# Gated cross-attention followed by a top-1 routed expert feed-forward layer

A Trainium2 kernel in raw Bass, and a series of changes to it. Each change is traced through the code, then its result is given.

The kernel processes 2048 rows as 16 tiles of 128. Each tile is normalised, projected to queries, attended over 77 context rows, projected back, added to the residual and routed to one of eight experts, with the tile stages staggered over one software-pipelined loop. Each finished row, 520 floats wide, goes to the DRAM buffer `scratch`; ranks computed by matmul then sort the rows into 23 expert slots, and a second loop gathers each slot, runs the two expert matmuls with weights held in SBUF, and scatters the result to `out`. `Queues` keeps one instruction list and one counting semaphore per engine, while loads use one semaphore each and the row, gather and output transfers rotate over a few. `emit` issues a wait only when the engine has not already waited for an equal or higher value, and many setup buffers are views of tensors that the loops later reuse.

## The inputs

The reference program's inputs, by name, type and shape:

~~~text
x: float32 [2, 1024, 256]
ctx_1024: float32 [2, 77, 256]
mask_BxS2_bf0: bool [2, 77]
g_xattn: float32 [1]
g_ffn: float32 [1]
L0_xattn_wq: float32 [256, 256]
L0_xattn_bq: float32 [256]
L0_xattn_wk: float32 [256, 256]
L0_xattn_bk: float32 [256]
L0_xattn_wv: float32 [256, 256]
L0_xattn_bv: float32 [256]
L0_xattn_wo: float32 [256, 256]
L0_xattn_bo: float32 [256]
L0_ffn_Wr: float32 [256, 8]
L0_ffn_br: float32 [8]
L0_ffn_ln_g: float32 [256]
L0_ffn_ln_b: float32 [256]
L0_ffn_W1: float32 [8, 256, 1024]
L0_ffn_b1: float32 [8, 1024]
L0_ffn_W2: float32 [8, 1024, 256]
L0_ffn_b2: float32 [8, 256]
~~~

## The kernel

This version passes the check below.

~~~python
from contextlib import ExitStack
import concourse.bass as bass
from concourse import mybir
F32 = mybir.dt.float32
BF16 = mybir.dt.bfloat16
I32 = mybir.dt.int32
U8 = mybir.dt.uint8
ALU = mybir.AluOpType
ACT = mybir.ActivationFunctionType
AX = mybir.AxisListType
B, S, D = 2, 1024, 256
H, DH = 16, 16
LK = 77
E, F = 8, 1024
T = B * S
NT = T // 128
TPB = NT // B
NS = NT + E - 1
NC = 10
HK = H * LK
PW = 520
NEG = -1.0e30
EPS = 1e-5
CONST_COLS = [
    ("ident", 128), ("bdm", 8), ("causal", LK),
    ("w8", 8), ("w8m", 8), ("k128", 24), ("tri8", 64), ("iota23", NS), ("iota128", 128),
    ("pcol", 1), ("t1", NT), ("mhalf", 1),
]
CONST_AT = {}
_at = 0
for _n, _w in CONST_COLS:
    CONST_AT[_n] = (_at, _at + _w)
    _at += _w
CONST_W = _at
def chunk_head(c):
    return min((128 * c) // LK, H - 3)
class Queues:
    def __init__(self, sems):
        self.sems = sems
        self.items = {k: [] for k in sems}
        self.count = {k: 0 for k in sems}
    def put(self, eng, fn, *waits, inc=True):
        self.items[eng].append((fn, [w for w in waits if w is not None], inc))
        if inc:
            self.count[eng] += 1
        return (self.sems[eng], self.count[eng])
    def emit(self, name, eng):
        passed = {}
        for fn, waits, inc in self.items[name]:
            need = {}
            for sem, v in waits:
                if passed.get(id(sem), 0) < v and need.get(id(sem), (None, 0))[1] < v:
                    need[id(sem)] = (sem, v)
            for sem, v in need.values():
                eng.wait_ge(sem, v)
                passed[id(sem)] = v
            ins = fn(eng)
            if inc:
                ins.then_inc(self.sems[name], 1)
def flamingo(nc, x, ctx_in, mask, g_x, g_f, wq, bq, wk, bk, wv, bv, wo, bo,
             Wr, br, ln_g, ln_b, W1, b1, W2, b2, consts, sel, out):
    scratch = nc.dram_tensor("rows_dram", [T, PW], F32, kind="Internal").ap()
    x_rows = x.rearrange("b s d -> (b s) d")
    out_rows = out.rearrange("b s d -> (b s) d")
    with ExitStack() as ctx:
        def sb(name, shape, dt=F32):
            return ctx.enter_context(nc.sbuf_tensor(name, shape, dt))
        def sem(name):
            return ctx.enter_context(nc.semaphore(name))
        W1s = sb("W1s", [128, E * 2048])
        W2s = sb("W2s", [128, E * 2048])
        cst = sb("cst", [128, CONST_W])
        xs = sb("xs", [128, NT, D])
        wT = {n: sb(f"{n}T", [128, 2, D]) for n in ("wq", "wo")}
        bcol = sb("bcol", [128, 8])
        bob = sb("bob", [128, D])
        brb = sb("brb", [128, E])
        wrs = sb("wrs", [128, 2, E])
        gx = sb("gx", [128, 2])
        tg = sb("tg", [128, 2])
        maskr = sb("maskr", [128, B * LK], U8)
        valid = sb("valid", [128, B, LK])
        vm = sb("vm", [128, 16])
        pois = sb("pois", [128, 2 * B])
        cz = sb("cz", [128, 2 * B])
        vcol = sb("vcol", [128, B])
        Kbd = sb("Kbd", [128, B, 2, 8 * LK])
        VB = sb("VB", [128, B, NC, 51])
        bias0 = sb("bias0", [128, B, LK], BF16)
        identb = sb("identb", [128, 128], BF16)
        upperb = sb("upperb", [128, 128], BF16)
        onesb = sb("onesb", [128, 128], BF16)
        st = sb("st", [128, 4, 8])
        mv1 = sb("mv1", [128, 4, 4])
        mv2 = sb("mv2", [128, 4, 8])
        xT = sb("xT", [128, 2, 2, 128])
        QT = sb("QT", [128, 2, 2, 128])
        mx = sb("mx", [128, 2, H])
        Pb = sb("Pb", [128, 2, NC * 128])
        PT = sb("PT", [128, 2, NC, 128])
        rden = sb("rden", [128, 2, H])
        On = sb("On", [128, 2, D])
        OT = sb("OT", [128, 2, 2, 128])
        xl = sb("xl", [128, 2, D])
        xlT = sb("xlT", [128, 2, 2, 128])
        xh = sb("xh", [128, 2, D])
        pay = sb("pay", [128, 2, PW])
        Lg = sb("Lg", [128, 2, 4, E])
        oh = sb("oh", [128, NT, E], BF16)
        idxg = sb("idxg", [128, NS], I32)
        idxs = sb("idxs", [128, NS], I32)
        slot_e = sb("slot_e", [128, NS], I32)
        flat = "p c n -> p (c n)"
        pt0, pt1 = PT[:, 0, :, :].rearrange(flat), PT[:, 1, :, :].rearrange(flat)
        selv = Pb[0:LK, 0, :]
        for j, n in enumerate(("wk", "wv")):
            wT[n] = Pb[:, 1, 512 * j:512 * j + 512].rearrange("p (k d) -> p k d", k=2)
        bvb = Pb[:, 1, 1024:1280]
        vnat = pt0[0:LK, 0:B * H * 17].rearrange("p (b h w) -> p b h w", b=B, w=17)
        bmask = pt0[:, 768:768 + NC * 51]
        ctxs = pt1[0:LK, 0:512].rearrange("p (b d) -> p b d", b=B)
        ctxT = pt1[:, 512:820].rearrange("p (k n) -> p k n", k=2)
        KT = pt1[:, 820:1128].rearrange("p (m b k) -> p m b k", m=2, b=B)
        upper = pt1[:, 1128:1256]
        brow = QT[0:8, 0, 0, :]
        vtmp = OT[0:LK, 0, :, :].rearrange("p k n -> p (k n)")
        kflat = Kbd[:, :, :, :].rearrange("p b m n -> p (b m n)")
        zin = kflat[:, 0:3 * PW].rearrange("p (n w) -> p n w", n=3)
        yo = kflat[:, 3 * PW:3 * PW + 2 * D].rearrange("p (n w) -> p n w", n=2)
        b1c = kflat[:, 2100:2100 + 8 * NS].rearrange("p (c s) -> p c s", c=8)
        b1s = xs[0:E, 0:4, :].rearrange("p t d -> p (t d)")
        b2s = xs[0:E, 4, :]
        znT = xlT
        dsp = xh[:, :, :].rearrange("p n d -> p (n d)")
        hA = Pb[:, :, 0:F]
        hT = PT[:, :, 0:8, :]
        def cv(name):
            a, b_ = CONST_AT[name]
            return cst[:, a:b_]
        ident = cv("ident")
        pS = ctx.enter_context(nc.psum_tensor("pS", [128, 4, 512], F32))
        pT = ctx.enter_context(nc.psum_tensor("pT", [128, 2, 512], F32))
        pA = ctx.enter_context(nc.psum_tensor("pA", [128, 512], F32))
        pB = ctx.enter_context(nc.psum_tensor("pB", [128, 512], F32))
        q = Queues({n: sem(f"s_{n}") for n in ("pe", "act", "dve", "pool", "sp")})
        put = q.put
        dsem = {}
        def load(eng, key, dst, src, *waits):
            s = dsem[key] = sem(f"d_{key}")
            put(eng, lambda e: e.dma_start(dst, src).then_inc(s, 16), *waits, inc=False)
            return (s, 16)
        def mm(o, l, r, *waits, start=True, stop=True, inc=True, skip=False):
            return put("pe", lambda e: e.matmul(o, l, r, start=start, stop=stop, skip_group_check=skip),
                       *waits, inc=inc)
        def tr(o, i, *waits, inc=True, idn=None):
            n = i.shape[0]
            idn = ident if idn is None else idn
            return put("pe", lambda e: e.transpose(o, i, idn[0:n, 0:n]), *waits, inc=inc)
        def cp(eng, o, i, *waits):
            if eng == "act":
                return put("act", lambda e: e.activation(o, i, ACT.Copy), *waits)
            return put(eng, lambda e: e.tensor_copy(o, i), *waits)
        def act(o, i, f, *waits, **kw):
            return put("act", lambda e: e.activation(o, i, f, **kw), *waits)
        def ts(eng, o, i, s1, s2, o0, o1, *waits):
            if o1 is None:
                return put(eng, lambda e: e.tensor_scalar(o, i, s1, None, o0), *waits)
            return put(eng, lambda e: e.tensor_scalar(o, i, s1, s2, o0, o1), *waits)
        def tt(eng, o, a, b_, op, *waits):
            return put(eng, lambda e: e.tensor_tensor(o, a, b_, op), *waits)
        def stt(o, a, s, b_, o0, o1, *waits):
            return put("dve", lambda e: e.scalar_tensor_tensor(out=o, in0=a, scalar=s, in1=b_, op0=o0, op1=o1),
                       *waits)
        def red(o, i, op, *waits):
            return put("dve", lambda e: e.tensor_reduce(o, i, AX.X, op), *waits)
        w_nat = {"wq": wq, "wk": wk, "wv": wv, "wo": wo}
        d_cst = load("sp", "cst", cst[:, :], consts)
        wr4 = {"wk": OT[:, :, :, :].rearrange("p a k n -> p a (k n)"), "wv": xl[:, :, :], "wq": On[:, :, :], "wo": pay[:, 0, 0:512].rearrange(
            "p (k d) -> p k d", k=2)}
        d_ctx = load("act", "ctx", ctxs, ctx_in.rearrange("b k d -> k b d"))
        d_w = {}
        for n in ("wk", "wv", "wq", "wo"):
            d_w[n] = load("sp", n, wr4[n], w_nat[n].rearrange("(k p) d -> p k d", p=128))
        d_x = {}
        for c in range(4):
            if c == 1:
                d_sel = load("sp", "sel", selv, sel[0:LK, 0:NC * 128])
                d_bm = load("sp", "bm", bmask, sel[:, NC * 128:NC * 179])
                d_up = load("sp", "up", upper, sel[:, NC * 179:NC * 179 + 128])
            d_x[c] = load("sp", f"x{c}", xs[:, 4 * c:4 * c + 4, :],
                          x_rows[512 * c:512 * c + 512, :].rearrange("(t p) d -> p t d", p=128))
        d_mr = load("act", "mr", maskr[:, :], mask.rearrange("b k -> (b k)").partition_broadcast(128))
        d_gx = load("act", "gx", gx[:, 0:1], g_x.partition_broadcast(128))
        d_gf = load("act", "gf", gx[:, 1:2], g_f.partition_broadcast(128))
        d_bc = {}
        for j, (n, a) in enumerate((("bq", bq), ("bk", bk), ("lng", ln_g), ("lnb", ln_b))):
            d_bc[n] = load("pool", n, brow[2 * j:2 * j + 2, :], a.rearrange("(k p) -> k p", p=128))
        bqc, bkc, lgc, lbc = (bcol[:, 2 * j:2 * j + 2] for j in range(4))
        d_bv = load("act", "bv", bvb, bv.partition_broadcast(128))
        d_bo = load("act", "bo", bob[:, :], bo.partition_broadcast(128))
        d_br = load("act", "br", brb[:, :], br.partition_broadcast(128))
        d_wr = load("act", "wr", wrs[:, :, :], Wr.rearrange("(k p) e -> p k e", p=128))
        d_W1, d_W2 = [], []
        for e_ in range(E):
            d_W1.append(load("sp", f"W1_{e_}", W1s[:, 2048 * e_:2048 * e_ + 2048].rearrange("p (k f) -> p k f", k=2),
                             W1[e_].rearrange("(k p) f -> p k f", p=128)))
            d_W2.append(load("sp", f"W2_{e_}", W2s[:, 2048 * e_:2048 * e_ + 2048].rearrange("p (k f) -> p k f", k=8),
                             W2[e_].rearrange("(k p) f -> p k f", p=128)))
        t_idb = cp("dve", identb[:, :], ident, d_cst)
        t_upb = cp("dve", upperb[:, :], upper, d_up)
        t_one = put("dve", lambda e: e.memset(onesb[:, :], 1.0))
        t_pad = put("dve", lambda e: e.memset(pay[:, :, 513:PW], 0.0))
        t_tg = act(tg[:, :], gx[:, :], ACT.Tanh, d_gx, d_gf)
        t_bo = ts("dve", bob[:, :], bob[:, :], tg[:, 0:1], None, ALU.mult, None, d_bo, t_tg)
        v2 = valid[:, :, :].rearrange("p b k -> p (b k)")
        t_v = ts("dve", v2, maskr[:, :], -1.0, 1.0, ALU.mult, ALU.add, d_mr)
        nb, nall, aall, nbc, rn, oma = (vm[:, 0:2], vm[:, 2:3], vm[:, 3:4], vm[:, 4:6], vm[:, 6:8], vm[:, 8:9])
        t_nb = red(nb, valid[:, :, :], ALU.add, t_v)
        t = tt("dve", nall, nb[:, 0:1], nb[:, 1:2], ALU.add, t_nb)
        t_a = ts("dve", aall, nall, 0.0, None, ALU.is_equal, None, t)
        t_oma = ts("dve", oma, aall, -NEG, NEG, ALU.mult, ALU.add, t_a)
        t = ts("dve", nbc, nb, 1.0, None, ALU.max, None, t_nb)
        t_rn = put("dve", lambda e: e.reciprocal(rn, nbc), t)
        scr = xT[:, :, :, :].rearrange("p a b c -> p (a b c)")
        t_pz = None
        for b in range(B):
            seen = scr[:, 0:LK]
            causal = cv("causal")
            t = stt(seen, causal, 1.0, valid[:, b, :], ALU.is_lt, ALU.mult, d_cst, t_v, t_pz)
            t = red(cz[:, 2 * b:2 * b + 1], seen, ALU.add, t)
            t = tt("dve", cz[:, 2 * b:2 * b + 1], cz[:, 2 * b:2 * b + 1], aall, ALU.add, t, t_a)
            t_c1 = tt("dve", cz[:, 2 * b + 1:2 * b + 2], nb[:, b:b + 1], aall, ALU.add, t_nb)
            inv = scr[:, 80:161]
            t = ts("dve", scr[:, 80:157], valid[:, b, :], -1.0, 1.0, ALU.mult, ALU.add, t, t_v, t_pz)
            t = tt("dve", scr[:, 160:160 + LK], scr[:, 80:157], causal, ALU.max, t)
            t_pz = ts("dve", bias0[:, b, :], scr[:, 160:160 + LK], oma, None, ALU.mult, None, t, t_oma)
        t_bias0 = t_pz
        t = put("dve", lambda e: e.reciprocal(cz[:, :], cz[:, :]), t_c1, t_pz)
        t_pois = ts("dve", pois[:, :], cz[:, :], 0.0, None, ALU.mult, None, t)
        free = {"A": None, "B": None, "S0": None, "S1": None, "T0": None, "T1": None}
        bank = {"A": pA, "B": pB, "S0": pS[:, 0, :], "S1": pS[:, 2, :], "T0": pT[:, 0, :], "T1": pT[:, 1, :]}
        t = tr(pB[:, 0:8], brow, *d_bc.values(), d_cst)
        t_bcol = free["B"] = cp("dve", bcol[:, :], pB[:, 0:8], t)
        for b in range(B):
            t = tr(bank["T0"][0:LK, 128 * b:128 * b + 128], valid[:, b, :], t_v, d_cst, inc=(b == 1))
        t_vc = free["T0"] = ts(
            "dve", vcol[0:LK, :], bank["T0"][0:LK, 0:256].rearrange("p (b n) -> p b n", b=B)[:, :, 0], aall[0:LK, :],
            None, ALU.add, None, t, t_a)
        for b in range(B):
            for k in range(2):
                t = tr(pA[:, 160 * k + LK * b:160 * k + LK * b + LK], ctxs[0:LK, b, 128 * k:128 * k + 128],
                       d_ctx, d_cst, inc=(b == B - 1 and k == 1))
        t_ctxT = cp("act", ctxT, pA[:, 0:320].rearrange("p (k n) -> p k n", k=2)[:, :, 0:B * LK], t)
        free["A"] = t_ctxT
        t_wT = {}
        for n, bk_ in (("wk", "T0"), ("wv", "T1"), ("wq", "T0"), ("wo", "T1")):
            for k in range(2):
                for m in range(2):
                    t = tr(bank[bk_][:, 256 * k + 128 * m:256 * k + 128 * m + 128],
                           wr4[n][:, m, 128 * k:128 * k + 128], d_w[n], free[bk_], d_cst, inc=(k == 1 and m == 1))
            dst, src = wT[n][:, :, :].rearrange("p k d -> p (k d)"), bank[bk_]
            if n == "wo":
                t_wT[n] = ts("dve", dst, src[:, :], tg[:, 0:1], None, ALU.mult, None, t, t_tg)
            else:
                t_wT[n] = cp("act" if n == "wk" else "dve", dst, src[:, :], t)
            free[bk_] = t_wT[n]
        for m in range(2):
            for k in range(2):
                t = mm(pA[:, 160 * m:160 * m + B * LK], wT["wk"][:, k, 128 * m:128 * m + 128], ctxT[:, k, :],
                       t_wT["wk"], t_ctxT, free["A"], start=(k == 0), stop=(k == 1), inc=(m == 1 and k == 1))
        for m in range(2):
            t_k = ts("dve", KT[:, m, :, :].rearrange("p b k -> p (b k)"), pA[:, 160 * m:160 * m + B * LK],
                     bkc[:, m:m + 1], None, ALU.add, None, t, t_bcol)
        free["A"] = t_k
        for b in range(B):
            for k in range(2):
                t = mm(pB[0:LK, 256 * b:256 * b + 256], ctxT[:, k, LK * b:LK * b + LK], wT["wv"][:, k, :],
                       t_wT["wv"], t_ctxT, free["B"], start=(k == 0), stop=(k == 1), inc=(b == 1 and k == 1))
        t1 = t_wT["wk"]
        for b in range(B):
            u = tt("dve", vtmp, pB[0:LK, 256 * b:256 * b + 256], bvb[0:LK, :], ALU.add, t, d_bv, t1)
            free["B"] = u
            t1 = ts("dve", vnat[:, b, :, 0:16], vtmp.rearrange("p (h d) -> p h d", h=H),
                    vcol[0:LK, b:b + 1], None, ALU.mult, None, u, t_vc)
            t2 = cp("dve", vnat[:, b, :, 16:17], vcol[0:LK, b:b + 1].unsqueeze(1).broadcast_to([LK, H, 1]), t_vc)
        t_vb = None
        for b in range(B):
            for c in range(NC):
                h0 = chunk_head(c)
                t = mm(bank[f"T{b}"][:, 51 * c:51 * c + 51], selv[:, 128 * c:128 * c + 128],
                       vnat[:, b, h0:h0 + 3, :], t2, d_sel, free[f"T{b}"], inc=(c == NC - 1))
            t_vb = tt("dve", VB[:, b, :, :].rearrange("p c w -> p (c w)"), bank[f"T{b}"][:, 0:NC * 51], bmask,
                      ALU.mult, t, d_bm)
            free[f"T{b}"] = t_vb
        KV = scr[:, 0:B * LK].rearrange("p (b k) -> p b k", b=B)
        KI = scr[:, 160:160 + B * LK].rearrange("p (b k) -> p b k", b=B)
        t_inv = ts("dve", KI, valid[:, :, :], -1.0, 1.0, ALU.mult, ALU.add, t_v, t_pois)
        t_kbd = None
        for m in range(2):
            t = tt("dve", KV, KT[:, m, :, :], valid[:, :, :], ALU.mult, t_k, t_kbd)
            t = red(vm[:, 10:12], KV, ALU.add, t)
            t = tt("dve", vm[:, 12:14], vm[:, 10:12], rn, ALU.mult, t, t_rn)
            for b in range(B):
                t1 = stt(KT[:, m, b, :], KI[:, b, :], vm[:, 12 + b:13 + b], KV[:, b, :], ALU.mult, ALU.add, t, t_inv)
                t_kbd = tt("dve", Kbd[:, b, m, :].rearrange("p (j k) -> p j k", j=8),
                           KT[:, m, b, :].unsqueeze(1).broadcast_to([128, 8, LK]),
                           cv("bdm").unsqueeze(2).broadcast_to([128, 8, LK]), ALU.mult, t1, d_cst)
        t_setup = t_kbd
        tok = {}
        mhalf = cv("mhalf")
        rsem = [sem(f"d_row{n}") for n in range(2)]
        def ln1(i):
            j = i % 4
            t = put("dve", lambda e: e.bn_stats(st[:, j, 0:6], xs[:, i, :]), d_x[i // 4], tok.get(("xh", i - 4)))
            t = put("dve", lambda e: e.bn_aggr(mv1[:, j, 0:2], st[:, j, 0:6]), t)
            t = ts("pool", mv1[:, j, 2:3], mv1[:, j, 1:2], EPS, None, ALU.add, None, t)
            t = tt("pool", mv1[:, j, 3:4], mv1[:, j, 2:3], mhalf, ALU.pow, t, d_cst)
            w = tok.get(("xT_pe", i - 2))
            tok["xh", i] = ts("pool", xh[:, i % 2, :], xs[:, i, :], mv1[:, j, 0:1],
                              mv1[:, j, 3:4], ALU.subtract, ALU.mult, t, w)
            tok["xb", i] = tt("pool", xs[:, i, :], xs[:, i, :], bob[:, :], ALU.add, tok["xh", i], t_bo)
        def xT_pe(i):
            for k in range(2):
                t = tr(pA[:, 128 * k:128 * k + 128], xh[:, i % 2, 128 * k:128 * k + 128], tok["xh", i], free["A"],
                       inc=(k == 1))
            tok["xT_pe", i] = t
            tok["xT", i] = free["A"] = cp("act", xT[:, i % 2, :, :].rearrange("p k n -> p (k n)"), pA[:, 0:256], t,
                                          tok.get(("Q_pe", i - 2)), t_setup)
        def q_pe(i):
            for m in range(2):
                for k in range(2):
                    t = mm(pA[:, 256 + 128 * m:384 + 128 * m], wT["wq"][:, k, 128 * m:128 * m + 128],
                           xT[:, i % 2, k, :], tok["xT", i], free["A"], t_wT["wq"], start=(k == 0), stop=(k == 1),
                           inc=(m == 1 and k == 1))
            tok["Q_pe", i] = t
            for m in range(2):
                u = act(QT[:, i % 2, m, :], pA[:, 256 + 128 * m:384 + 128 * m], ACT.Identity, t, t_bcol,
                        tok.get(("S_pe", i - 2, 1)), bias=bqc[:, m:m + 1])
            tok["Q", i] = free["A"] = u
        def s_pe(i, m):
            b, first = i // TPB, i % TPB == 0
            for n in range(2):
                o = pS[:, 2 * m + n, 0:308]
                t = mm(o, QT[:, i % 2, m, :], Kbd[:, b, m, 308 * n:308 * n + 308], tok["Q", i], free[f"S{m}"], t_setup,
                       stop=not first, inc=(n == 1 and not first))
                if first:
                    t = mm(o.rearrange("p (h k) -> p h k", h=4), identb[:, :],
                           bias0[:, b, :].unsqueeze(1).broadcast_to([128, 4, LK]), t_idb, t_bias0, start=False,
                           inc=(n == 1))
            tok["S_pe", i, m] = t
        def smax(i, m):
            s4 = pS[:, 2 * m:2 * m + 2, 0:308].rearrange("p n (h k) -> p n h k", h=4)
            mxv = mx[:, i % 2, 8 * m:8 * m + 8].rearrange("p (n h) -> p n h", n=2)
            t = red(mxv, s4, ALU.max, tok["S_pe", i, m])
            p4 = Pb[:, i % 2, 616 * m:616 * m + 616].rearrange("p (n h k) -> p n h k", n=2, h=4)
            t = tt("dve", p4, s4, mxv.unsqueeze(3).broadcast_to([128, 2, 4, LK]), ALU.subtract, t,
                   tok.get(("PT_pe", i - 2)), t_vb)
            free[f"S{m}"] = t
            p2 = Pb[:, i % 2, 616 * m:616 * m + 616]
            tok["P", i, m] = act(p2, p2, ACT.Exp, t, scale=0.25)
        def pt_pe(i, g):
            bk_ = ("T0", "T1", "T0")[g]
            cs = range(4 * g, min(4 * g + 4, NC))
            for c in cs:
                n = min(128, HK - 128 * c)
                last = min(128 * c + 127, HK - 1)
                t = tr(bank[bk_][0:n, 128 * (c - 4 * g):128 * (c - 4 * g) + 128], Pb[:, i % 2, 128 * c:128 * c + n],
                       tok["P", i, 0 if last < 616 else 1], free[bk_], inc=(c == cs[-1]))
            if g == 2:
                tok["PT_pe", i] = t
            w = tok.get(("PV_pe", i - 2))
            if g < 2:
                u = cp("act", PT[:, i % 2, 4 * g:4 * g + 4, :].rearrange("p c n -> p (c n)"), bank[bk_][:, :], t, w,
                       t_vb)
            else:
                cp("act", PT[:, i % 2, 8, :], bank[bk_][:, 0:128], t, w)
                u = cp("act", PT[0:80, i % 2, 9, :], bank[bk_][0:80, 128:256], t, w)
            tok["PT", i, g] = free[bk_] = u
        def pv_pe(i):
            b = i // TPB
            for c in range(NC):
                n = min(128, HK - 128 * c)
                h0 = chunk_head(c)
                t = mm(pB[:, 17 * h0:17 * h0 + 51], PT[0:n, i % 2, c, :], VB[0:n, b, c, :], tok["PT", i, c // 4],
                       free["B"], t_vb, start=(c == 0), stop=(c == NC - 1), inc=(c == NC - 1), skip=True)
            tok["PV_pe", i] = t
            o3 = pB[:, 0:272].rearrange("p (h w) -> p h w", h=H)
            t = ts("dve", rden[:, i % 2, :].unsqueeze(2), o3[:, :, 16:17], 1e-30, None, ALU.max, None, t)
            t = put("dve", lambda e: e.reciprocal(rden[:, i % 2, :], rden[:, i % 2, :]), t)
            tok["On", i] = free["B"] = tt(
                "dve", On[:, i % 2, :].rearrange("p (h d) -> p h d", h=H), o3[:, :, 0:16],
                rden[:, i % 2, :].unsqueeze(2).broadcast_to([128, H, 16]), ALU.mult, t, tok.get(("OT_pe", i - 2)),
                t_wT["wq"])
        def ot_pe(i):
            for k in range(2):
                t = tr(pA[:, 128 * k:128 * k + 128], On[:, i % 2, 128 * k:128 * k + 128], tok["On", i], free["A"],
                       inc=(k == 1))
            tok["OT_pe", i] = t
            tok["OT", i] = free["A"] = cp("act", OT[:, i % 2, :, :].rearrange("p k n -> p (k n)"), pA[:, 0:256], t,
                                          tok.get(("pr_pe", i - 2)))
        def proj(i):
            for k in range(2):
                t = mm(pB[:, 0:256], OT[:, i % 2, k, :], wT["wo"][:, k, :], tok["OT", i], free["B"], t_wT["wo"],
                       start=(k == 0), stop=(k == 1), inc=(k == 1))
            tok["pr_pe", i] = t
            j = i % 4
            p = pay[:, i % 2, :]
            x2 = xs[:, i, :]
            t = tt("dve", x2, pB[:, 0:256], x2, ALU.add, t, tok["xb", i])
            free["B"] = t
            b, first = i // TPB, i % TPB == 0
            pc = pois[:, 2 * b + (0 if first else 1):2 * b + (1 if first else 2)]
            tok["px2", i] = ts("pool", p[:, 256:512], x2, pc, None, ALU.add, None, t, t_pois, tok.get(("row", i - 2)),
                               t_wT["wo"])
            t0 = put("dve", lambda e: e.bn_stats(st[:, j, 0:6], x2), t)
            t = put("dve", lambda e: e.bn_aggr(mv2[:, j, 0:2], st[:, j, 0:6]), t0)
            t = ts("pool", mv2[:, j, 2:3], mv2[:, j, 1:2], EPS, None, ALU.add, None, t)
            t_r1 = tt("pool", mv2[:, j, 3:4], mv2[:, j, 2:3], mhalf, ALU.pow, t)
            tok["xl", i] = ts("dve", xl[:, i % 2, :], x2, mv2[:, j, 0:1], mv2[:, j, 3:4], ALU.subtract, ALU.mult, t_r1,
                              tok.get(("xlT_pe", i - 2)), tok.get(("z", i - 2)), t_wT["wv"])
            t = tt("pool", mv2[:, j, 4:5], mv2[:, j, 3:4], mv2[:, j, 3:4], ALU.mult, t_r1)
            t = tt("pool", mv2[:, j, 5:6], mv2[:, j, 4:5], mv2[:, j, 1:2], ALU.mult, t)
            t = ts("pool", mv2[:, j, 5:6], mv2[:, j, 5:6], EPS, None, ALU.add, None, t)
            t = tt("pool", mv2[:, j, 6:7], mv2[:, j, 5:6], mhalf, ALU.pow, t)
            tok["z", i] = ts("pool", p[:, 0:256], xl[:, i % 2, :], mv2[:, j, 6:7], None, ALU.mult, None, t,
                             tok["xl", i])
        def xlT_pe(i):
            for k in range(2):
                t = tr(pA[:, 128 * k:128 * k + 128], xl[:, i % 2, 128 * k:128 * k + 128], tok["xl", i], free["A"],
                       inc=(k == 1))
            tok["xlT_pe", i] = t
            tok["xlT", i] = free["A"] = cp("act", xlT[:, i % 2, :, :].rearrange("p k n -> p (k n)"), pA[:, 0:256], t,
                                           tok.get(("lg_pe", i - 2)))
        def router(i):
            for k in range(2):
                t = mm(pB[:, 0:E], xlT[:, i % 2, k, :], wrs[:, k, :], tok["xlT", i], free["B"], d_wr, start=(k == 0),
                       stop=(k == 1), inc=(k == 1))
            tok["lg_pe", i] = t
            L0, L1, L2, L3 = (Lg[:, i % 2, n, :] for n in range(4))
            p = pay[:, i % 2, :]
            t = tt("dve", L0, pB[:, 0:E], brb[:, :], ALU.add, t, d_br, tok.get(("gate", i - 2)))
            free["B"] = t
            t = red(L3[:, 0:1], L0, ALU.max, t)
            t = ts("dve", L0, L0, L3[:, 0:1], None, ALU.subtract, None, t)
            t_e = act(L1, L0, ACT.Exp, t, accum_out=L3[:, 1:2])
            t = stt(L2, L0, 0.0, cv("w8"), ALU.is_equal, ALU.mult, t)
            t = red(L3[:, 2:3], L2, ALU.max, t)
            t = stt(L3[:, 3:4], L3[:, 2:3], 8.0, L3[:, 2:3], ALU.is_lt, ALU.mult, t)
            tok["oh", i] = ts("dve", oh[:, i, :], cv("w8m"), L3[:, 3:4], None, ALU.is_equal, None, t)
            t = put("dve", lambda e: e.reciprocal(L3[:, 4:5], L3[:, 1:2]), t_e)
            t = ts("dve", p[:, 512:513], L3[:, 4:5], tg[:, 1:2], None, ALU.mult, None, t, tok.get(("row", i - 2)))
            tok["gate", i] = t
            s = rsem[i % 2]
            put("pool", lambda e: e.dma_start(scratch[128 * i:128 * i + 128, :], p).then_inc(s, 16), t,
                tok["z", i], tok["px2", i], t_pad, inc=False)
            tok["row", i] = (s, 16 * (i // 2 + 1))
        ln1(0)
        ln1(1)
        xT_pe(0)
        q_pe(0)
        for m in range(2):
            s_pe(0, m)
            smax(0, m)
        for i in range(1, NT + 4):
            if i < NT:
                xT_pe(i)
            if i - 1 < NT:
                pt_pe(i - 1, 0)
                pt_pe(i - 1, 1)
            if i < NT:
                q_pe(i)
            if 0 <= i - 3 < NT:
                xlT_pe(i - 3)
            if i - 1 < NT:
                pt_pe(i - 1, 2)
                pv_pe(i - 1)
            if i < NT:
                s_pe(i, 0)
                smax(i, 0)
            if 0 <= i - 3 < NT:
                router(i - 3)
            if i + 1 < NT:
                ln1(i + 1)
            if i - 1 < NT:
                ot_pe(i - 1)
            if i < NT:
                s_pe(i, 1)
                smax(i, 1)
            if i - 1 < NT:
                proj(i - 1)
        d_b1 = load("sp", "b1", b1s, b1, tok["px2", 3], tok["z", 3])
        d_b2 = load("sp", "b2", b2s, b2, tok["px2", 4], tok["z", 4])
        t_oh = tok["oh", NT - 1]
        rk = pS[:, 0, 0:128].rearrange("p (i e) -> p i e", e=E)
        cnt = pT[:, 0, 0:E]
        for i in range(NT):
            t = mm(cnt, onesb[:, :], oh[:, i, :], t_oh, t_one, free["T0"], start=(i == 0), stop=(i == NT - 1),
                   inc=(i == NT - 1))
        t_cnt = t
        t = mm(rk, upperb[:, :], oh[:, :, :], t_upb, free["S0"], stop=False, inc=False, skip=True)
        for n in range(1, NT):
            t = mm(rk[:, n:NT, :], onesb[:, :], oh[:, 0:NT - n, :], start=False, stop=(n == NT - 1),
                   inc=(n == NT - 1), skip=True)
        t_rk = t
        last_row = [tok["row", NT - 1 - n] for n in range(2)]
        w0 = Pb[:, 0, :]
        cmpv = w0[:, 0:E * NT].rearrange("p (e k) -> p e k", e=E)
        tiles, ends, base = dsp[:, 0:8], dsp[:, 8:16], dsp[:, 16:24]
        kk = cv("k128")
        t = tt("dve", cmpv, cnt.unsqueeze(2).broadcast_to([128, E, NT]),
               kk[:, 0:NT].unsqueeze(1).broadcast_to([128, E, NT]), ALU.is_gt, t_cnt, tok["PT_pe", NT - 1])
        t = red(tiles, cmpv, ALU.add, t)
        t8 = w0[:, 128:192].rearrange("p (e k) -> p e k", e=E)
        t = tt("dve", t8, tiles.unsqueeze(1).broadcast_to([128, E, E]), cv("tri8").rearrange("p (e k) -> p e k", e=E),
               ALU.mult, t, d_cst)
        t_ends = red(ends, t8, ALU.add, t)
        t = tt("dve", base, ends, tiles, ALU.subtract, t_ends)
        t = ts("dve", base, base, 128.0, None, ALU.mult, None, t)
        pos3 = w0[:, 192:320].rearrange("p (i e) -> p i e", e=E)
        t = tt("dve", pos3, rk, base.unsqueeze(1).broadcast_to([128, NT, E]), ALU.add, t, t_rk)
        t = tt("dve", pos3, pos3, oh[:, :, :], ALU.mult, t)
        pos, rr, ss = dsp[:, 32:48], dsp[:, 48:64], dsp[:, 64:80]
        t_pos = red(pos, pos3, ALU.add, t)
        ge = w0[:, 320:320 + 24 * NT].rearrange("p (i k) -> p i k", k=24)
        t_ge = tt("dve", ge, pos.unsqueeze(2).broadcast_to([128, NT, 24]),
                  kk.unsqueeze(1).broadcast_to([128, NT, 24]), ALU.is_ge, t_pos)
        t = red(ss, ge, ALU.add, t_ge)
        t = stt(rr, ss, -128.0, pos, ALU.mult, ALU.add, t)
        t_rr = ts("dve", rr, rr, 128.0, None, ALU.add, None, t)
        ohs = w0[:, 704:704 + NT * NS].rearrange("p (i s) -> p i s", s=NS)
        t_ohs = tt("dve", ohs, ge[:, :, 0:NS], ge[:, :, 1:NS + 1], ALU.subtract, t_ge)
        R = xT[:, :, :, :].rearrange("p a b c -> p (a b c)").bitcast(BF16)[:, 0:NT * 2 * NS].rearrange(
            "p (i v s) -> p i v s", v=2, s=NS)
        t1 = ts("dve", R[:, :, 0, :], ohs, cv("pcol"), None, ALU.mult, None, t_ohs, tok["Q_pe", NT - 1],
                tok["Q_pe", NT - 2])
        t_R = tt("dve", R[:, :, 1, :], ohs, cv("t1").unsqueeze(2).broadcast_to([128, NT, NS]), ALU.mult, t_ohs)
        ohr = Pb[:, 1, :].bitcast(BF16)[:, 0:NT * 128].rearrange("p (i r) -> p i r", r=128)
        ids = pT[:, 1, 0:2 * NS]
        for i in range(NT):
            t = ts("dve", ohr[:, i, :], cv("iota128"), rr[:, i:i + 1], None, ALU.is_equal, None, t_rr,
                   tok["PT_pe", NT - 2])
            t_ids = mm(ids, ohr[:, i, :], R[:, i, :, :].rearrange("p v s -> p (v s)"), t, t_R, free["T1"],
                       start=(i == 0), stop=(i == NT - 1))
        cs = w0[:, 1072:1072 + NS * E].rearrange("p (s e) -> p s e", e=E)
        t = tt("dve", cs, ends.unsqueeze(1).broadcast_to([128, NS, E]),
               cv("iota23").unsqueeze(2).broadcast_to([128, NS, E]), ALU.is_le, t_ends)
        ef = dsp[:, 80:80 + NS]
        t = red(ef, cs, ALU.add, t)
        t_ef = ts("dve", ef, ef, float(E - 1), None, ALU.min, None, t)
        t_se = cp("dve", slot_e[:, :], ef, t_ef)
        ohe = dsp[0:E, 112:112 + NS]
        t_ohe = ts("dve", ohe, ef[0:E, :], cv("pcol")[0:E, :], None, ALU.is_equal, None, t_ef)
        for c in range(8):
            t = mm(pS[:, 2, NS * c:NS * c + NS], b1s[:, 128 * c:128 * c + 128], ohe, t_ohe, d_b1, free["S1"],
                   inc=(c == 7))
        t_b1 = cp("dve", kflat[:, 2100:2100 + 8 * NS], pS[:, 2, 0:8 * NS], t, tok["S_pe", NT - 1, 1])
        free["S0"], free["S1"] = t_b1, t_b1
        idf, emp = dsp[:, 160:160 + NS], dsp[:, 192:192 + NS]
        idp = dsp[:, 224:224 + 2 * NS]
        t = cp("dve", idp, ids, t_ids)
        free["T1"] = t
        free["T0"] = t
        t = stt(idf, idp[:, NS:2 * NS], 128.0, idp[:, 0:NS], ALU.mult, ALU.add, t)
        t_ig = ts("dve", idxg[:, :], idf, -128.0, 0.0, ALU.add, ALU.max, t)
        t = ts("dve", emp, idf, 128.0, 8192.0, ALU.is_lt, ALU.mult, t)
        t_is = stt(idxs[:, :], idf, -128.0, emp, ALU.add, ALU.add, t)
        regs = {}
        gsem = [sem(f"d_g{n}") for n in range(3)]
        osem = [sem(f"d_o{n}") for n in range(2)]
        def gather(s):
            put("pool", lambda e: e.indirect_dma_start(
                zin[:, s % 3, :], None, scratch, bass.IndirectOffsetOnAxis(ap=idxg[:, s:s + 1], axis=0)
            ).then_inc(gsem[s % 3], 16), t_ig, *last_row, tok.get(("y", s - 3)), tok.get(("zT_pe", s - 3)),
                tok["S_pe", NT - 1, 1], inc=False)
            tok["g", s] = (gsem[s % 3], 16 * (s // 3 + 1))
        def zT_pe(s):
            for k in range(2):
                t = tr(pA[:, 128 * k:128 * k + 128], zin[:, s % 3, 128 * k:128 * k + 128], tok["g", s], free["A"],
                       inc=(k == 1))
            tok["zT_pe", s] = t
            for k in range(2):
                u = ts("dve", znT[:, s % 2, k, :], pA[:, 128 * k:128 * k + 128], lgc[:, k:k + 1], lbc[:, k:k + 1],
                       ALU.mult, ALU.add, t, tok.get(("h_pe", s - 2, 1)), tok["lg_pe", NT - 1], t_bcol)
            tok["zT", s] = free["A"] = u
        def h_pe(s, n):
            bk_ = f"S{s % 2}"
            o = pS[:, 2 * (s % 2) + n, :]
            if n == 0:
                def ld(e):
                    regs[s] = e.value_load(slot_e[0:1, s:s + 1], min_val=0, max_val=E - 1)
                put("pe", ld, t_se, inc=False)
            def m2(k):
                return lambda e: e.matmul(o, znT[:, s % 2, k, :],
                                          W1s[:, bass.ds(regs[s] * 2048 + (1024 * k + 512 * n), 512)],
                                          start=(k == 0), stop=(k == 1))
            wts = d_W1 if s == 0 else []
            put("pe", m2(0), tok["zT", s], free[f"h{s % 2}{n}"], *wts, inc=False)
            t = tok["h_pe", s, n] = put("pe", m2(1))
            w = tok.get(("hT_pe", s - 2, n))
            u = cp("act" if n == 0 else "dve", hA[:, s % 2, 512 * n:512 * n + 512], o, t, w, t_ids)
            tok["h", s, n] = free[f"h{s % 2}{n}"] = u
        def hT_pe(s, n):
            bk_ = f"T{n}"
            for c in range(4):
                t = tr(bank[bk_][:, 128 * c:128 * c + 128], hA[:, s % 2, 512 * n + 128 * c:512 * n + 128 * c + 128],
                       tok["h", s, n], free[bk_], inc=(c == 3))
            tok["hT_pe", s, n] = t
            w = tok.get(("y_pe", s - 2))
            for c in range(4):
                o, i_ = hT[:, s % 2, 4 * n + c, :], bank[bk_][:, 128 * c:128 * c + 128]
                bc = b1c[:, 4 * n + c, s:s + 1]
                if n == 0:
                    u = act(o, i_, ACT.Relu, t, w, t_b1, bias=bc)
                else:
                    u = ts("dve", o, i_, bc, 0.0, ALU.add, ALU.max, t, w, t_b1)
            tok["hT", s, n] = free[bk_] = u
        def y_pe(s):
            o = pB[:, 0:256]
            mm(o, ohe[:, s:s + 1].broadcast_to([E, 128]), b2s, t_ohe, d_b2, free["B"], stop=False, inc=False)
            def m2(c):
                return lambda e: e.matmul(o, hT[:, s % 2, c, :],
                                          W2s[:, bass.ds(regs[s] * 2048 + 256 * c, 256)],
                                          start=False, stop=(c == 7))
            wts = d_W2 if s == 0 else []
            for c in range(8):
                t = put("pe", m2(c), tok["hT", s, c // 4], *wts, inc=(c == 7))
            tok["y_pe", s] = t
            zi = zin[:, s % 3, :]
            tok["y", s] = free["B"] = stt(yo[:, s % 2, :], o, zi[:, 512:513], zi[:, 256:512], ALU.mult, ALU.add, t,
                                          tok.get(("o", s - 2)))
            put("pool", lambda e: e.indirect_dma_start(
                out_rows, bass.IndirectOffsetOnAxis(ap=idxs[:, s:s + 1], axis=0), yo[:, s % 2, :], None,
                bounds_check=T - 1, oob_is_err=False).then_inc(osem[s % 2], 16), tok["y", s], t_is, inc=False)
            tok["o", s] = (osem[s % 2], 16 * (s // 2 + 1))
        for n in range(2):
            free[f"h0{n}"], free[f"h1{n}"] = free["S0"], free["S1"]
        for s in range(3):
            gather(s)
        zT_pe(0)
        h_pe(0, 0)
        h_pe(0, 1)
        zT_pe(1)
        for s in range(NS):
            if s + 1 < NS:
                h_pe(s + 1, 0)
            hT_pe(s, 0)
            if s + 1 < NS:
                h_pe(s + 1, 1)
            hT_pe(s, 1)
            if s + 2 < NS:
                zT_pe(s + 2)
            y_pe(s)
            if s + 3 < NS:
                gather(s + 3)
        put("sp", lambda e: e.nop(), tok["o", NS - 1], tok["o", NS - 2], inc=False)
        block = ctx.enter_context(nc.Block())
        @block.sync
        def _(e):
            q.emit("sp", e)
        @block.gpsimd
        def _(e):
            q.emit("pool", e)
        @block.scalar
        def _(e):
            q.emit("act", e)
        @block.vector
        def _(e):
            q.emit("dve", e)
        @block.tensor
        def _(e):
            q.emit("pe", e)
def constants():
    import numpy as np
    c = np.zeros((128, CONST_W), np.float32)
    p = np.arange(128)
    def put(name, v):
        a, b_ = CONST_AT[name]
        c[:, a:b_] = v
    put("ident", np.eye(128))
    put("bdm", (p[:, None] // 16) == np.arange(8)[None, :])
    bm = np.zeros((128, NC, 3, 17))
    sel = np.zeros((128, NC * 179 + 128), np.float32)
    for ch in range(NC):
        for r in range(128):
            row = 128 * ch + r
            if row < HK:
                bm[r, ch, row // LK - chunk_head(ch), :] = 1
                sel[row % LK, row] = 1
    sel[:, NC * 128:NC * 179] = bm.reshape(128, -1)
    sel[:, NC * 179:] = p[:, None] < p[None, :]
    put("causal", np.arange(LK)[None, :] > p[:, None])
    put("w8", 8 - np.arange(8)[None, :])
    put("w8m", (8 - np.arange(8)[None, :]) % 8)
    put("k128", 128 * np.arange(24)[None, :])
    put("tri8", (np.arange(8)[None, :] <= np.arange(8)[:, None]).reshape(1, 64))
    put("iota23", np.arange(NS)[None, :])
    put("iota128", p[None, :])
    put("pcol", p[:, None])
    put("t1", 1 + np.arange(NT)[None, :])
    put("mhalf", -0.5)
    return c, sel
_INS = ["x", "ctx_1024", "mask_BxS2_bf0", "g_xattn", "g_ffn", "L0_xattn_wq", "L0_xattn_bq", "L0_xattn_wk",
        "L0_xattn_bk", "L0_xattn_wv", "L0_xattn_bv", "L0_xattn_wo", "L0_xattn_bo", "L0_ffn_Wr", "L0_ffn_br",
        "L0_ffn_ln_g", "L0_ffn_ln_b", "L0_ffn_W1", "L0_ffn_b1", "L0_ffn_W2", "L0_ffn_b2"]
def kernel(**inputs):
    import numpy as _np
    import concourse.bacc as _bacc
    from concourse import mybir as _mybir
    from concourse.bass_utils import run_bass_kernel_spmd as _run
    nc = _bacc.Bacc("TRN2", target_bir_lowering=False, num_devices=1)
    arrays, args = {}, []
    named = [(n, _np.ascontiguousarray(inputs[n])) for n in _INS]
    named += list(zip(("consts", "sel"), constants()))
    for name, a in named:
        arrays[f"in_{name}_dram"] = a
        args.append(nc.dram_tensor(f"in_{name}_dram", a.shape, _mybir.dt.from_np(a.dtype), kind="ExternalInput").ap())
    args.append(nc.dram_tensor("out_0_dram", (B, S, D), F32, kind="ExternalOutput").ap())
    flamingo(nc, *args)
    r = _run(nc, [arrays], core_ids=[0])
    return r.results[0]["out_0_dram"]
~~~

## The check

Each version is built for the chip and then run in the instruction-level simulator with its race detector on. The run must end, and the outputs must be finite and agree with the reference within bounds. A version can fail by a data race (a PSUM bank conflict among them), a semaphore race, a deadlock, NaN or inf, wrong values, a read of memory that it has not written, or a refusal by the build. The simulator fills memory that was never written with NaN and refuses most reads of bytes that still belong to an earlier tile.

## Change 1, to the kernel above

~~~diff
--- before.py
+++ after.py
@@ -275,7 +275,7 @@
         for b in range(B):
             for k in range(2):
                 t = mm(pB[0:LK, 256 * b:256 * b + 256], ctxT[:, k, LK * b:LK * b + LK], wT["wv"][:, k, :],
-                       t_wT["wv"], t_ctxT, free["B"], start=(k == 0), stop=(k == 1), inc=(b == 1 and k == 1))
+                       t_wT["wv"], t_ctxT, start=(k == 0), stop=(k == 1), inc=(b == 1 and k == 1))
         t1 = t_wT["wk"]
         for b in range(B):
             u = tt("dve", vtmp, pB[0:LK, 256 * b:256 * b + 256], bvb[0:LK, :], ALU.add, t, d_bv, t1)
@@ -334,7 +334,7 @@
                            inc=(m == 1 and k == 1))
             tok["Q_pe", i] = t
             for m in range(2):
-                u = act(QT[:, i % 2, m, :], pA[:, 256 + 128 * m:384 + 128 * m], ACT.Identity, t, t_bcol,
+                u = act(QT[:, i % 2, m, :], pA[:, 256 + 128 * m:384 + 128 * m], ACT.Identity, t, d_bc["bq"],
                         tok.get(("S_pe", i - 2, 1)), bias=bqc[:, m:m + 1])
             tok["Q", i] = free["A"] = u
         def s_pe(i, m):
~~~

The change removes the `free["B"]` wait from the value-projection matmuls into `pB` and makes the `QT` activation wait on `d_bc["bq"]` in place of `t_bcol`. Two things are to be checked: whether the value-projection matmuls write `pB` only after the copy into `bcol` has read it, and whether the `QT` activation reads `bqc` only after that copy has written `bcol`.

`t_bcol` is the 29th counted DVE instruction: twelve precede the loop that fills `cz`, that loop adds seven per pass for two passes, and the `reciprocal` and `t_pois` follow. `t_vc` is 30 and the copy `t_wT["wv"]` is 31. The value projection still waits for `t_wT["wv"]`, and PE has already waited for 31, because the `wo` transposes wait for `free["T1"]`, which is that copy. The Trainium skill's page "PSUM — Partial Sum Buffer" calls the VectorE queue strict FIFO, so at 31 the 29th instruction has finished reading `pB`. `free["B"]` asked only for 29.

`d_bc["bq"]` says that a part of `brow` has landed and says nothing of `bcol`. The activation also waits for `t`, whose matmuls waited for `t_wT["wq"]`, number 32. On ACT itself, the `xT` copy of tile 0 stands earlier and waits for `t_setup`, number 58. Both lie above 29, so `bqc` is written before it is read. The transpose that reads `brow` precedes that copy, so writing `QT` over `brow` is ordered too.

Verdict: it passes the check.

Result: the version passed the check.

## Change 2, to the kernel above

~~~diff
--- before.py
+++ after.py
@@ -22,7 +22,7 @@
 NEG = -1.0e30
 EPS = 1e-5
 CONST_COLS = [
-    ("ident", 128), ("bdm", 8), ("causal", LK),
+    ("ident", 128), ("bdm", 8), ("bmask", NC * 51), ("causal", LK), ("upper", 128),
     ("w8", 8), ("w8m", 8), ("k128", 24), ("tri8", 64), ("iota23", NS), ("iota128", 128),
     ("pcol", 1), ("t1", NT), ("mhalf", 1),
 ]
@@ -71,14 +71,17 @@
         W2s = sb("W2s", [128, E * 2048])
         cst = sb("cst", [128, CONST_W])
         xs = sb("xs", [128, NT, D])
-        wT = {n: sb(f"{n}T", [128, 2, D]) for n in ("wq", "wo")}
+        wraw = sb("wraw", [128, 2, D])
+        wT = {n: sb(f"{n}T", [128, 2, D]) for n in ("wq", "wk", "wv", "wo")}
         bcol = sb("bcol", [128, 8])
+        bvb = sb("bvb", [128, D])
         bob = sb("bob", [128, D])
         brb = sb("brb", [128, E])
         wrs = sb("wrs", [128, 2, E])
         gx = sb("gx", [128, 2])
         tg = sb("tg", [128, 2])
         maskr = sb("maskr", [128, B * LK], U8)
+        maskc = sb("maskc", [128, B], U8)
         valid = sb("valid", [128, B, LK])
         vm = sb("vm", [128, 16])
         pois = sb("pois", [128, 2 * B])
~~~

The change adds `bmask` and `upper` columns to `CONST_COLS` and allocates `wraw`, `bvb`, `maskc` and separate `wT` buffers for `wk` and `wv`. Two things are to be checked: whether `CONST_AT`, the array from `constants()` and every `cv` reader agree on the widened layout, and whether all the SBUF tensors together fit in the space each partition offers.

`CONST_AT` and `CONST_W` are both built from `CONST_COLS`, and `constants()` sizes its array by `CONST_W`, which grows from 486 to 1124. `cv` and the inner `put` look columns up by name, so every existing name moves together on both sides. No line fills the new columns and no line calls `cv("bmask")` or `cv("upper")`; the kernel's `bmask` and `upper` are views of `PT`. The layout agrees.

The Trainium skill's page "SBUF — State Buffer" leaves about 208 KiB per partition after the DMA scratch. `W1s` and `W2s` take 131072, `cst` now 4496, `xs` 16384, `wraw` 2048, the four `wT` buffers 8192 and `bvb` 1024. The new `wT` and `bvb` buffers hold space although those names are later rebound to views of `Pb`.

Adding every tensor in order through `xl` gives 211568 bytes before any padding. That leaves about 1200, and `xlT`, `[128, 2, 2, 128]` in fp32, needs 2048. Padding only shrinks the remainder, so the allocation of `xlT` cannot be met.

Verdict: the build refuses it.

Result: the version was refused by the build.

~~~text
AssertionError: ran out of SBUF while allocating tensor xlT (dt.float32[128, 2, 2, 128]); need 2048B, have 1056B (base=228288, top=229344)
  line 721, in kernel: flamingo(nc, *args)
  line 108, in flamingo: xlT = sb("xlT", [128, 2, 2, 128])
  line 67, in sb: return ctx.enter_context(nc.sbuf_tensor(name, shape, dt))
~~~

## Change 3, to the kernel above

~~~diff
--- before.py
+++ after.py
@@ -270,7 +270,7 @@
                        t_wT["wk"], t_ctxT, free["A"], start=(k == 0), stop=(k == 1), inc=(m == 1 and k == 1))
         for m in range(2):
             t_k = ts("dve", KT[:, m, :, :].rearrange("p b k -> p (b k)"), pA[:, 160 * m:160 * m + B * LK],
-                     bkc[:, m:m + 1], None, ALU.add, None, t, t_bcol)
+                     bkc[:, m:m + 1], None, ALU.add, None, t, d_bc["bk"])
         free["A"] = t_k
         for b in range(B):
             for k in range(2):
~~~

The change makes the add that writes `KT` wait on `d_bc["bk"]` in place of `t_bcol`. Two things are to be checked: whether the copy from `pB` into `bcol` has completed before the add reads `bkc`, and whether every later DVE instruction still waits for its own producers, given the values that `Queues.emit` records in `passed`.

The copy into `bcol` is the 29th counted DVE instruction and the two `KT` adds are the 34th and 35th. `d_bc["bk"]` covers only the load into `brow`. The adds still wait for `t`, the last K-projection matmul. Ahead of that matmul in PE's list stand the `wk` transposes, which wait for `free["T0"]`, `t_vc`, number 30, and the `wo` transposes, which wait for `free["T1"]`, the `wv` copy, number 31. PE therefore issues the projection only once `s_dve` has reached 31. VectorE is a strict FIFO, so the 29th instruction has completed by then, and `bkc` is written when the add reads it.

`passed` takes a value only from a wait that `emit` really issues. Before the adds, DVE's entry for `s_dve` is 27, from `t_pois`; without `t_bcol` it stays there, and a lower entry can only make a later wait be issued. The next `s_dve` need is 36, where the first `vnat` write waits for `u`. The entry for `bk`'s own semaphore becomes 16, which no other DVE instruction asks for. No producer's wait is skipped.

Verdict: it passes the check.

Result: the version passed the check.

## Change 4, to the kernel above

~~~diff
--- before.py
+++ after.py
@@ -209,7 +209,6 @@
         t_idb = cp("dve", identb[:, :], ident, d_cst)
         t_upb = cp("dve", upperb[:, :], upper, d_up)
         t_one = put("dve", lambda e: e.memset(onesb[:, :], 1.0))
-        t_pad = put("dve", lambda e: e.memset(pay[:, :, 513:PW], 0.0))
         t_tg = act(tg[:, :], gx[:, :], ACT.Tanh, d_gx, d_gf)
         t_bo = ts("dve", bob[:, :], bob[:, :], tg[:, 0:1], None, ALU.mult, None, d_bo, t_tg)
         v2 = valid[:, :, :].rearrange("p b k -> p (b k)")
@@ -451,8 +450,8 @@
             t = ts("dve", p[:, 512:513], L3[:, 4:5], tg[:, 1:2], None, ALU.mult, None, t, tok.get(("row", i - 2)))
             tok["gate", i] = t
             s = rsem[i % 2]
-            put("pool", lambda e: e.dma_start(scratch[128 * i:128 * i + 128, :], p).then_inc(s, 16), t,
-                tok["z", i], tok["px2", i], t_pad, inc=False)
+            put("pool", lambda e: e.dma_start(scratch[128 * i:128 * i + 128, 0:513], p[:, 0:513]).then_inc(s, 16), t,
+                tok["z", i], tok["px2", i], inc=False)
             tok["row", i] = (s, 16 * (i // 2 + 1))
         ln1(0)
         ln1(1)
@@ -712,6 +711,8 @@
     named = [(n, _np.ascontiguousarray(inputs[n])) for n in _INS]
     named += list(zip(("consts", "sel"), constants()))
     for name, a in named:
+        if a.dtype == _np.bool_:
+            a = a.view(_np.uint8)
         arrays[f"in_{name}_dram"] = a
         args.append(nc.dram_tensor(f"in_{name}_dram", a.shape, _mybir.dt.from_np(a.dtype), kind="ExternalInput").ap())
     args.append(nc.dram_tensor("out_0_dram", (B, S, D), F32, kind="ExternalOutput").ap())
~~~

The change drops the memset of the padding in `pay`, narrows the row DMA into `scratch` to 513 columns, and passes boolean inputs as `uint8` views. Two things are to be checked: whether the `uint8` view of the mask matches what `maskr` and the computation of `valid` expect, and whether `gather` reads only columns of `scratch` that the row DMA has written.

`maskr` is declared `U8`, and `valid` is computed from it as mask times -1.0 plus 1.0. A boolean array holds one byte of 0 or 1 per element, so its `uint8` view keeps the shape, the size and the values. The declared input dtype then equals that of `maskr`, and the load is a plain copy. The mask is in order. Nothing refers to `t_pad` after the edit either.

`scratch` is `[T, PW]` with `PW = 520`. The row DMA now writes `scratch[128 * i:128 * i + 128, 0:513]`, so columns 513 to 519 of all 2048 rows are never written, and the simulator holds NaN there. `gather` still fills `zin[:, s % 3, :]`, a full row of 520 per index. The first gather, for slot 0, therefore moves 128 rows, each ending in seven unwritten floats.

The later code reads only `0:256`, `256:512` and `512:513` of `zin`, so a chip would carry unused bytes and its outputs would not suffer. The check's demand on never-written memory is what is broken.

Verdict: it produces NaN or inf.

Result: the version produced NaN or inf.

~~~text
NonfiniteError: rows_dram has 896 nan elements, 1.3461538461538463% of the runs that the gather moves
~~~

## Change 5, to the kernel above

~~~diff
--- before.py
+++ after.py
@@ -174,32 +174,37 @@
         def red(o, i, op, *waits):
             return put("dve", lambda e: e.tensor_reduce(o, i, AX.X, op), *waits)
         w_nat = {"wq": wq, "wk": wk, "wv": wv, "wo": wo}
-        d_cst = load("sp", "cst", cst[:, :], consts)
-        wr4 = {"wk": OT[:, :, :, :].rearrange("p a k n -> p a (k n)"), "wv": xl[:, :, :], "wq": On[:, :, :], "wo": pay[:, 0, 0:512].rearrange(
-            "p (k d) -> p k d", k=2)}
-        d_ctx = load("act", "ctx", ctxs, ctx_in.rearrange("b k d -> k b d"))
-        d_w = {}
-        for n in ("wk", "wv", "wq", "wo"):
-            d_w[n] = load("sp", n, wr4[n], w_nat[n].rearrange("(k p) d -> p k d", p=128))
-        d_x = {}
-        for c in range(4):
-            if c == 1:
-                d_sel = load("sp", "sel", selv, sel[0:LK, 0:NC * 128])
-                d_bm = load("sp", "bm", bmask, sel[:, NC * 128:NC * 179])
-                d_up = load("sp", "up", upper, sel[:, NC * 179:NC * 179 + 128])
-            d_x[c] = load("sp", f"x{c}", xs[:, 4 * c:4 * c + 4, :],
-                          x_rows[512 * c:512 * c + 512, :].rearrange("(t p) d -> p t d", p=128))
+        wr4 = {"wk": OT[:, :, :, :].rearrange("p a k n -> p a (k n)"), "wv": xl[:, :, :], "wq": On[:, :, :],
+               "wo": pay[:, 0, 0:512].rearrange("p (k d) -> p k d", k=2)}
+        def load_w(eng, n):
+            return load(eng, n, wr4[n], w_nat[n].rearrange("(k p) d -> p k d", p=128))
+        def load_x(c):
+            return load("sp", f"x{c}", xs[:, 4 * c:4 * c + 4, :],
+                        x_rows[512 * c:512 * c + 512, :].rearrange("(t p) d -> p t d", p=128))
+        d_w, d_x, d_bc = {}, {}, {}
+        d_ctx = load("sp", "ctx", ctxs, ctx_in.rearrange("b k d -> k b d"))
+        d_id = load("act", "id", ident, consts[:, 0:128])
         d_mr = load("act", "mr", maskr[:, :], mask.rearrange("b k -> (b k)").partition_broadcast(128))
+        d_w["wk"] = load_w("sp", "wk")
+        d_w["wv"] = load_w("sp", "wv")
+        d_x[0] = load_x(0)
+        d_w["wq"] = load_w("sp", "wq")
+        d_cst = load("sp", "cst", cst[:, 128:CONST_W], consts[:, 128:CONST_W])
+        d_sel = load("sp", "sel", selv, sel[0:LK, 0:NC * 128])
+        d_bm = load("sp", "bm", bmask, sel[:, NC * 128:NC * 179])
+        for j, (n, a) in enumerate((("bq", bq), ("bk", bk), ("lng", ln_g), ("lnb", ln_b))):
+            d_bc[n] = load("act" if j < 2 else "pool", n, brow[2 * j:2 * j + 2, :], a.rearrange("(k p) -> k p", p=128))
+        bqc, bkc, lgc, lbc = (bcol[:, 2 * j:2 * j + 2] for j in range(4))
+        d_bv = load("act", "bv", bvb, bv.partition_broadcast(128))
         d_gx = load("act", "gx", gx[:, 0:1], g_x.partition_broadcast(128))
         d_gf = load("act", "gf", gx[:, 1:2], g_f.partition_broadcast(128))
-        d_bc = {}
-        for j, (n, a) in enumerate((("bq", bq), ("bk", bk), ("lng", ln_g), ("lnb", ln_b))):
-            d_bc[n] = load("pool", n, brow[2 * j:2 * j + 2, :], a.rearrange("(k p) -> k p", p=128))
-        bqc, bkc, lgc, lbc = (bcol[:, 2 * j:2 * j + 2] for j in range(4))
-        d_bv = load("act", "bv", bvb, bv.partition_broadcast(128))
-        d_bo = load("act", "bo", bob[:, :], bo.partition_broadcast(128))
-        d_br = load("act", "br", brb[:, :], br.partition_broadcast(128))
-        d_wr = load("act", "wr", wrs[:, :, :], Wr.rearrange("(k p) e -> p k e", p=128))
+        d_bo = load("pool", "bo", bob[:, :], bo.partition_broadcast(128))
+        d_br = load("pool", "br", brb[:, :], br.partition_broadcast(128))
+        d_wr = load("pool", "wr", wrs[:, :, :], Wr.rearrange("(k p) e -> p k e", p=128))
+        d_w["wo"] = load_w("sp", "wo")
+        for c in range(1, 4):
+            d_x[c] = load_x(c)
+        d_up = load("sp", "up", upper, sel[:, NC * 179:NC * 179 + 128])
         d_W1, d_W2 = [], []
         for e_ in range(E):
             d_W1.append(load("sp", f"W1_{e_}", W1s[:, 2048 * e_:2048 * e_ + 2048].rearrange("p (k f) -> p k f", k=2),
~~~

The change reorders the input loads across the queues and splits the constants load, so that `ident` arrives under `d_id` and the remaining columns under `d_cst`. Two things are to be checked: whether every read of `ident` is ordered after the transfer that signals `d_id`, and whether `upper`, now loaded later, is copied into `upperb` before `PT` is written over it.

`ident` is `cst[:, 0:128]`. After the change the ACT queue loads those columns and signals `d_id`, while the SP queue loads `cst[:, 128:CONST_W]` and signals `d_cst`. `d_id` stands on its own assignment line and in no wait list. The first DVE instruction, `t_idb = cp("dve", identb[:, :], ident, d_cst)`, reads all 128 identity columns and waits for `d_cst` alone.

The Trainium skill's page "DMA: Bandwidth & Descriptors" states that only the full completion count says a DMA's data has landed; transfers from different queues interleave. `d_cst` can thus reach 16 while the `ident` transfer is still writing, and the copy into `identb` races with it. The transpose of `brow` carries the same gap, but the copy has the single wait `d_cst`, whereas that transpose needs four bias loads as well. On a chip `identb` could hold stale bytes.

`upper` is sound. `t_upb` waits for `d_up` and is DVE instruction 2, and ACT copies into `PT` that wait for `t_vb`, DVE number 43, stand in ACT's list ahead of the first copies over `upper`.

Verdict: it fails with a data race.

Result: the version failed with a data race.

~~~text
RaceCondition: Single-core race (core 0)
READ(cst) without proper synchronization with prior op WRITE(cst) that updates d_id to 16, but this READ only waited on d_id >= 0. The prior op is SDMA packets on HWDGE queue of Activation (qActDynamicHW) engines 0,1,2,3,4,5,6,7,8,9,10,11,12,13,14,15 (#0 on engine 0).
Prior Instruction I-744 : ACT DMACopy out=[dt.float32@cst_set:[[486, 128], [1, 128]]] in=[dt.float32@in_consts_dram_set:[[486, 128], [1, 128]]] queue=qActDynamicHW mode=Copy oob_is_err=True cce_op=AluOpType.bypass single_packet=False ant_dge_precooked=True  update:S[d_id]+=16
Current Instruction I-1276 : DVE TensorCopy wait:S[d_cst]>=16 out=[dt.bfloat16@identb_set:[[128, 128], [1, 128]]] in=[dt.float32@cst_set:[[486, 128], [1, 128]]]  update:S[s_dve]++1
~~~
